# A change to a kernel

A Trainium2 kernel in raw Bass. Each change is traced through the code before it is run; then its result is given, and at the end why.

## The inputs

From the reference program:

~~~python
kernel_name = 'mk_seq_preln_d1_jaxref_r4_6a69b6'
~~~

The reference program's inputs, by name, type and shape:

~~~text
L0_attn_x: float32 [2, 1024, 512]
L0_attn_w_qkv: float32 [512, 1536]
L0_attn_w_out: float32 [512, 512]
L0_attn_decay_param: float32 [16]
L0_ffn_gate_w: float32 [512, 8]
L0_ffn_w_gate: float32 [8, 512, 352]
L0_ffn_w_up: float32 [8, 512, 352]
L0_ffn_w_down: float32 [8, 352, 512]
L0_ffn_sw_gate: float32 [512, 704]
L0_ffn_sw_up: float32 [512, 704]
L0_ffn_sw_down: float32 [704, 512]
~~~

## The kernel

This version passes the check below. Parts that the changes do not touch are left out, as marked.

~~~python
from contextlib import ExitStack
import concourse.bass as bass
from concourse import mybir
P = 128
F32 = mybir.dt.float32
F32R = mybir.dt.float32r
I32 = mybir.dt.int32
U32 = mybir.dt.uint32
ALU = mybir.AluOpType
ACT = mybir.ActivationFunctionType
AX_X = mybir.AxisListType.X
LN_EPS = 1e-5
DEN_EPS = 1e-6
def preln_decay_attention_moe(nc, x, w_qkv, w_out, decay, gate_w, w_gate, w_up, w_down,
                              sw_gate, sw_up, sw_down, out):
    B, S, D = x.shape
    T = B * S
    HEADS = decay.shape[0]
    DH = D // HEADS
    E, _, F = w_gate.shape
    KC = D // P
    NT = T // P
    BLK = 512
    TPB = BLK // P
    NB = T // BLK
    BPS = S // BLK
    HALVES = sw_gate.shape[1] // F
    assert HALVES == 2 and NT % 4 == 0 and D == BLK
    FROWS = [min(P, F - P * c) for c in range((F + P - 1) // P)]
    FC = len(FROWS)
    TOPK = 2
    JOBS = (TOPK * T - E) // P + E
    JOBS -= 1 if (TOPK * T + E * (P - 1)) // P < JOBS else 0
    JW = JOBS + JOBS % 2
# ... lines 35 to 37 left out
    with ExitStack() as ctx:
        def sb(name, shape, dt=F32, stack=ctx):
            return stack.enter_context(nc.sbuf_tensor(name, shape, dt))
        def psum(name, shape, dt=F32, stack=ctx):
            return stack.enter_context(nc.psum_tensor(name, shape, dt))
        def sem(name):
            return ctx.enter_context(nc.semaphore(name))
        ident = sb("ident", [P, P])
        gw = sb("gw", [P, KC, E])
        logits = sb("logits", [P, NT, E])
# ... lines 48 to 69 left out
        xn = asb("xn", [P, D])
# ... lines 71 to 84 left out
        at_l = asb("at_l", [P, KC, BLK], F32R)
        x2 = asb("x2", [P, 2, D])
        xn2 = asb("xn2", [P, 2, D])
        xn2T = asb("xn2T", [P, KC, P])
# ... lines 89 to 94 stand in the diff
        x_job = msb("x_job", [P, 2, D])
        xT = msb("xT", [P, 2, KC, P])
        silu = msb("silu", [P, 2, F])
# ... lines 98 to 113 stand in the diff
        row_b = msb("row_b", [P, NT])
        tab_a = msb("tab_a", [P, NT, E])
        score = msb("score", [P, NT, E])
        top = msb("top", [P, NT, 8])
        top_i = msb("top_i", [P, NT, 8], U32)
        top_f = msb("top_f", [P, TOPK, NT])
        pick = msb("pick", [P, TOPK, NT, E])
        picked = msb("picked", [P, NT, E])
        count = msb("count", [P, E, NT])
        upto = msb("upto", [P, E, NT])
        base = msb("base", [P, E, NT])
        slot_e = msb("slot_e", [P, NT, E])
        jobs_f = msb("jobs_f", [P, E])
        jobs_i = msb("jobs_i", [P, E], I32)
        jobs_end = msb("jobs_end", [P, E])
        jobs_beg = msb("jobs_beg", [P, E])
        slot_f = msb("slot_f", [P, TOPK, NT])
        slot_i = msb("slot_i", [P, TOPK * NT], I32)
        slot_ji = msb("slot_ji", [P, TOPK * NT], I32)
        slot_pi = msb("slot_pi", [P, TOPK * NT], I32)
        slot_j = msb("slot_j", [P, TOPK * NT])
        slot_p = msb("slot_p", [P, TOPK * NT])
        hot_p = msb("hot_p", [P, 2, P])
        hot_j = msb("hot_j", [P, 2, 2, JW])
        past = msb("past", [P, JW, E])
        job_ef = msb("job_ef", [P, JW])
        job_e = msb("job_e", [P, JW], I32)
        job_tok1 = msb("job_tok1", [P, JW])
        job_pad = msb("job_pad", [P, JW])
        job_tok = msb("job_tok", [P, JW], I32)
        job_w = msb("job_w", [P, JW])
        idx_in = msb("idx_in", [P, 2], I32)
# ... lines 146 to 148 left out
        turn = psum("turn", [P, KC, P], stack=pa)
        RING = 5
        ring = [psum(f"ring{i}", [P, BLK], stack=pa) for i in range(RING)]
        ps_den = psum("ps_den", [P, BLK], stack=pa)
        ps_gate = psum("ps_gate", [P, NT, 4 * E], stack=pa)
        pa.close()
        pm = ExitStack()
# ... lines 156 to 177 stand in the diff
        v_item = lambda n, c: items[(n, c, "v")]
        release = []
        def bank(eng, freed_by, value):
            m = len(release)
# ... lines 182 to 190 left out
        def _(pe):
            def split_product(ps, pairs):
# ... lines 193 to 195 left out
                for i, (a, b) in enumerate(steps):
                    ins = pe.matmul(ps, a, b, start=(i == 0), stop=(i == len(steps) - 1))
                return ins
# ... lines 199 to 202 left out
            def turn_x1(t):
# ... lines 204 to 206 left out
                for k in chunks:
                    ins = pe.transpose(turn[:, k, :], xn[:, k * P:(k + 1) * P], ident[:, :])
                ins.then_inc(s["turned1"], 1)
            def project(n, c, z):
# ... lines 211 to 213 left out
                ps = bank(pe, freed, i + 1)
                pairs = []
                for k in chunks:
                    cols = slice(z * D + c * P, z * D + (c + 1) * P)
                    pairs.append(((wq_h[:, k, cols], wq_l[:, k, cols]), (xnT_h[:, n % 2, k, :], xnT_l[:, n % 2, k, :])))
                split_product(ps[:, :], pairs).then_inc(s[name + "_mm"], 1)
# ... lines 220 to 226 left out
            def expand(n):
                pe.wait_ge(s["rden_s"], n + 1)
                for c in chunks:
                    items[(n, c, "ex")] = len(release)
                    ps = bank(pe, "a_s", n * KC + c + 1)
                    pe.matmul(ps[:, :], of_head[:, c, :], rden[:, :], start=True, stop=True).then_inc(s["ex_mm"], 1)
            def output(n, j):
# ... lines 234 to 237 left out
                ps = bank(pe, "x2_s", n * TPB + j + 1)
                tok = slice(j * P, (j + 1) * P)
                split_product(ps[:, :], [((at_h[:, k, tok], at_l[:, k, tok]), (wo_h[:, k, :], wo_l[:, k, :]))
                                         for k in chunks]).then_inc(s["out_mm"], 1)
            def turn_x2(t):
# ... lines 243 to 245 left out
                for k in chunks:
                    ins = pe.transpose(turn[:, k, :], xn2[:, t % 2, k * P:(k + 1) * P], ident[:, :])
                ins.then_inc(s["turned2"], 1)
            def gate(t):
# ... lines 250 to 252 left out
                for k in chunks:
                    ins = pe.matmul(ps_gate[:, t, 0:E], xn2T[:, k, :], gw[:, k, :], start=(k == 0),
                                    stop=(k == KC - 1))
                ins.then_inc(s["gate_mm"], 1)
# ... lines 257 to 311 left out
            gate((NB - 1) * TPB - 1)
            expand(NB - 1)
            for j in range(TPB):
                output(NB - 1, j)
# ... lines 316 to 339 stand in the diff
                    pe.wait_ge(s["hidT_s"], u)
# ... lines 341 to 418 stand in the diff
                if t >= 2:
                    sp.wait_ge(s["xn1"], t - 1)
                sp.dma_start(x_in[:, t % 2, :], xf[t * P:(t + 1) * P, :]).then_inc(s[f"xl{t % 2}"], 16)
            def load_res(t):
# ... lines 423 to 432 left out
            for k in chunks:
# ... lines 434 to 438 left out
            for c in chunks:
                if c == 0:
                    sp.wait_ge(s["w_lo"], KC)
                sp.dma_start(w_raw[:, 0:D], w_out[c * P:(c + 1) * P, :]).then_inc(s["w_out_in"], 16)
                sp.wait_ge(s["w_lo"], KC + c + 1)
            sp.dma_start(gw[:, :, :], gate_w.rearrange("(k p) e -> p k e", p=P)).then_inc(s["gw_in"], 16)
# ... lines 445 to 457 left out
            shared = [(sg[:, :, :], sw_gate.rearrange("(k p) f -> p k f", p=P)),
                      (su[:, :, :], sw_up.rearrange("(k p) f -> p k f", p=P))]
            for h in range(HALVES):
                r0 = h * F
                full = (FC - 1) * P
                shared += [(sd[:, h, 0:FC - 1, :], sw_down[r0:r0 + full, :].rearrange("(c p) d -> p c d", p=P)),
                           (sd[0:FROWS[-1], h, FC - 1, :], sw_down[r0 + full:r0 + F, :])]
            def load_job_x(t):
                if t >= 2:
                    sp.wait_ge(s["turned_x"], t - 1)
                sp.dma_start(x_job[:, t % 2, :], xn2_d[t * P:(t + 1) * P, :]).then_inc(s[f"xin{t % 2}"], 16)
            load_job_x(0)
            load_job_x(1)
            for dst, src in shared:
                sp.dma_start(dst, src).then_inc(s["shared_in"], 16)
            for e in range(E):
                full = (FC - 1) * P
                sp.dma_start(wg[:, e], w_gate[e].rearrange("(k p) f -> p k f", p=P)).then_inc(s["routed_in"], 16)
                sp.dma_start(wu[:, e], w_up[e].rearrange("(k p) f -> p k f", p=P)).then_inc(s["routed_in"], 16)
                sp.dma_start(wd[:, e, 0:FC - 1, :], w_down[e, 0:full, :].rearrange("(c p) d -> p c d", p=P))\
                  .then_inc(s["routed_in"], 16)
                sp.dma_start(wd[0:FROWS[-1], e, FC - 1, :], w_down[e, full:F, :]).then_inc(s["routed_in"], 16)
            for t in range(2, NT):
# ... lines 481 to 488 stand in the diff
            def const(ins):
                step[0] += 1
                ins.then_inc(s["cst_a"], 1)
                pool.wait_ge(s["cst_a"], step[0])
            def band(ap, pattern, base, mult):
                const(pool.affine_select(out=ap, in_=ap, compare_op=ALU.is_ge, fill=0.0, base=base,
                                         pattern=pattern, channel_multiplier=mult))
            for g in range(P // DH):
                pool.dma_start(dec[g * DH:(g + 1) * DH, :], bass.AP(decay.tensor, g, [[0, DH], [P // DH, KC]]),
                               allow_slow_non_contiguous=True).then_inc(s["dec_in"], 16)
            const(pool.memset(ident[:, :], 0.0))
            const(pool.affine_select(out=ident[:, :], in_=ident[:, :], compare_op=ALU.not_equal, fill=1.0,
                                     base=0, pattern=[[-1, P]], channel_multiplier=1))
            const(pool.memset(neg_half[:, :], -0.5))
            pool.nop().then_inc(s["consts"], 1)
            def rstd_of(mv, ve, rs, gate, value, got, done):
                pool.wait_ge(s[gate], value)
                pool.tensor_scalar(ve, mv, LN_EPS, None, ALU.add).then_inc(s[got], 1)
# ... lines 507 to 517 left out
            for ap, pat in ((head_of, [[P, KC], [-DH, HEADS]]),):
                const(pool.memset(ap[:, :, :], 1.0))
                band(ap[:, :, :], pat, 0, 1)
                band(ap[:, :, :], [[-a, b] for a, b in pat], DH - 1, -1)
            const(pool.memset(of_head[:, :, :], 1.0))
# ... lines 523 to 537 left out
            const(pool.memset(zeros[:, :], 0.0))
            for ap in (out, xn2_d):
                for a in range(8):
                    pool.dma_start(ap[T:ROWS, a * (D // 8):(a + 1) * (D // 8)], zeros[:, :])\
                        .then_inc(s["pad_out"], 16)
            const(pool.memset(ones[:, :], 1.0))
            const(pool.memset(tri[:, :], 1.0))
            band(tri[:, :], [[1, P]], -1, -1)
# ... lines 546 to 554 stand in the diff
                return s[f"yo{(t - 1) % 2}"], 16 * ((t - 1) // 2 + 1)
            def add_shared(t):
# ... lines 557 to 563 stand in the diff
                pool.wait_ge(s["idxg_s"], seen)
                pool.wait_ge(s["turned_x"], free)
                pool.indirect_dma_start(x_job[:, b, :], None, xn2_d[:, :],
                                        bass.IndirectOffsetOnAxis(idx_in[:, b:b + 1], 0))\
                    .then_inc(s[f"gin{b}"], 16)
            def scatter(r, b):
                pool.wait_ge(s[f"yo{1 - b}"], 16 * (NT // 2) + 8 * (r + b))
                pool.tensor_copy(idx_out[:, b:b + 1], job_tok[:, bass.ds(r, 1)]).then_inc(s["idxs_s"], 1)
                seen, ready = pool.to_reg(r + 1), pool.to_reg(NT + r + 1)
                pool.wait_ge(s["x2_out0"], 8 * NT)
                pool.wait_ge(s["idxs_s"], seen)
# ... lines 575 to 597 stand in the diff
            act.activation(dec[:, :], dec[:, :], ACT.Exp, scale=-1.0).then_inc(s["dec_e"], 1)
            def hi_x(t):
                act.wait_ge(s["turned1"], t + 1)
                if t >= 2 * TPB:
                    act.wait_ge(s["q_mm"], KC * (t // TPB - 1))
                n, j = t // TPB, t % TPB
                act.copy(xnT_h[:, n % 2, :, j * P:(j + 1) * P], turn[:, :, :]).then_inc(s["hi1"], 1)
            def hi_w(k):
                if k < KC:
                    act.wait_ge(s["w_in"], 16 * (k + 1))
                    act.copy(wq_h[:, k, :], w_raw[:, :]).then_inc(s["w_hi"], 1)
                else:
                    act.wait_ge(s["w_out_in"], 16 * (k - KC + 1))
                    act.copy(wo_h[:, k - KC, :], w_raw[:, 0:D]).then_inc(s["w_hi"], 1)
# ... lines 612 to 621 left out
            def hi_a(n, c):
# ... lines 623 to 626 left out
                act.copy(at_h[:, c, :], num[:, n % 2, c, :]).then_inc(s["ah_s"], 1)
            def move_xn2T(t):
# ... lines 629 to 631 left out
                act.copy(xn2T[:, :, :], turn[:, :, :]).then_inc(s["xn2T_s"], 1)
# ... lines 633 to 642 left out
            for n in blocks:
# ... lines 644 to 653 left out
                if n:
                    for c in chunks:
# ... lines 656 to 668 left out
            for c in chunks:
                hi_a(NB - 1, c)
            for t in range((NB - 1) * TPB, NT):
                move_xn2T(t)
            def move_xT(t, b):
# ... lines 674 to 680 stand in the diff
            def move_y(t, b, first=False):
# ... lines 682 to 711 stand in the diff
            def link(ins):
                loc[0] += 1
                ins.then_inc(s["d_route"], 1)
                dve.wait_ge(s["d_route"], loc[0])
            dve.wait_ge(s["dec_e"], 1)
            dve.tensor_scalar(dec[:, :], dec[:, :], 1.0, None, ALU.add).then_inc(s["dec_1"], 1)
            dve.wait_ge(s["dec_1"], 1)
            dve.reciprocal(dec[:, :], dec[:, :]).then_inc(s["dec_ok"], 1)
# ... lines 720 to 727 left out
            def norm_x(t):
# ... lines 729 to 733 left out
                dve.tensor_scalar(xn[:, :], x_in[:, b, :], mean_var[:, b, 0:1], rstd[:, b:b + 1],
                                  ALU.subtract, ALU.mult).then_inc(s["xn1"], 1)
            def lo_x(t):
                n, j = t // TPB, t % TPB
                at = (slice(None), n % 2, slice(None), slice(j * P, (j + 1) * P))
# ... lines 739 to 741 left out
            def lo_w(k):
# ... lines 743 to 746 left out
                else:
                    dve.tensor_tensor(wo_l[:, k - KC, :], w_raw[:, 0:D], wo_h[:, k - KC, :].bitcast(F32),
                                      ALU.subtract).then_inc(s["w_lo"], 1)
            def states(n, c):
# ... lines 751 to 757 left out
                dve.scalar_tensor_tensor(out=phi_k[:, :], in0=exp_z[:, 0, :], scalar=1.0, in1=relu_z[:, 0, :],
                                         op0=ALU.min, op1=ALU.add).then_inc(s["phik_s"], 1)
# ... lines 760 to 766 left out
                dve.tensor_tensor_scan(run_k[:, :], dcol, phi_k[:, :], 0.0 if start else carry[:, 0, c:c + 1],
                                       ALU.mult, ALU.add).then_inc(s["sk_s"], 1)
                dve.wait_ge(s["kv_s"], i + 1)
                dve.tensor_tensor_scan(run_kv[:, :], dcol, kv[:, :], 0.0 if start else carry[:, 1, c:c + 1],
                                       ALU.mult, ALU.add).then_inc(s["skv_s"], 1)
# ... lines 772 to 906 left out
            norm_2(NT - 1)
            dve.wait_ge(s["gate_mm"], NT)
            dve.tensor_copy(logits[:, :, :], ps_gate[:, :, 0:E]).then_inc(s["logit_s"], 1)
# ... lines 910 to 989 stand in the diff
            def weigh_y(r, b):
# ... lines 991 to 1021 stand in the diff
        'L0_ffn_w_up', 'L0_ffn_w_down', 'L0_ffn_sw_gate', 'L0_ffn_sw_up', 'L0_ffn_sw_down']
def kernel(**inputs):
    import numpy as _np
# ... lines 1025 to 1033 left out
    B, S, D = inputs['L0_attn_x'].shape
    args.append(nc.dram_tensor("out_dram", (B * S + 128, D), _mybir.dt.float32, kind="ExternalOutput").ap())
    preln_decay_attention_moe(nc, *args)
    r = _run(nc, [arrays], core_ids=[0])
    return r.results[0]["out_dram"][:B * S].reshape(B, S, D)
~~~

## The check

Each version is built for the chip and then run in the instruction-level simulator with its race detector on. The run must end, and the outputs must be finite and agree with the reference within bounds. A version can fail by a data race, a semaphore race, a deadlock, NaN or inf, wrong values, a read of memory that it has not written, or a refusal by the build. The simulator fills memory that was never written with NaN and refuses most reads of bytes that still belong to an earlier tile.

## Change 1, to the kernel above

~~~diff
--- before.py
+++ after.py
@@ -89,6 +89,9 @@
         attn.close()
         moe = ExitStack()
         msb = lambda name, shape, dt=F32: sb(name, shape, dt, moe)
+        sg = msb("sg", [P, KC, HALVES * F])
+        su = msb("su", [P, KC, HALVES * F])
+        sd = msb("sd", [P, HALVES, FC, D])
         wg = msb("wg", [P, E, KC, F])
         wu = msb("wu", [P, E, KC, F])
         wd = msb("wd", [P, E, FC, D])
@@ -98,16 +101,14 @@
         hid = msb("hid", [P, 2, F])
         hidT = msb("hidT", [P, 2, FC, P])
         y_job = msb("y_job", [P, 2, D])
-        sg = msb("sg", [P, KC, HALVES * F])
-        su = msb("su", [P, KC, HALVES * F])
-        sd = msb("sd", [P, HALVES, FC, D])
         tri = msb("tri", [P, P])
         ones = msb("ones", [P, P])
         zeros = msb("zeros", [P, D // 8])
         iota_e = msb("iota_e", [P, E])
         iota_j = msb("iota_j", [P, JW])
         iota_p = msb("iota_p", [P, P])
-        token_1 = msb("token_1", [P, NT])
+        token_1 = msb("token_1", [P, TOPK, NT])
+        choice_w = msb("choice_w", [P, TOPK, NT])
         spare = msb("spare", [P, 1])
         not_first = msb("not_first", [P, E, NT])
         row_a = msb("row_a", [P, NT])
@@ -156,22 +157,26 @@
         turn_x = psum("turn_x", [P, KC, P], stack=pm)
         turn_h = psum("turn_h", [P, 4, P], stack=pm)
         ps_g = [psum(f"ps_g{i}", [P, 512], stack=pm) for i in range(2)]
-        ps_y = [psum(f"ps_y{i}", [P, D], stack=pm) for i in range(2)]
         ps_u = [psum(f"ps_u{i}", [P, 512], stack=pm) for i in range(2)]
+        ps_y = psum("ps_y", [P, D], stack=pm)
+        ps_rt = psum("ps_rt", [P, 512], stack=pm)
         pm.close()
         names = """w_in w_out_in w_hi w_lo consts dec_in dec_e dec_1 dec_ok gw_in xl0 xl1 stat1 var1 veps1 rstd1
             xn1 turned1 hi1 lo1 k_mm v_mm q_mm k_act q_act phik_s kv_s sk_s skv_s carry_s phiq_s qk_s num_s
             den_mm den_max rden_s ex_mm a_s ah_s al_s out_mm xr0 xr1 x2_s stat2 var2 veps2 rstd2_s xn2_s
             turned2 xn2T_s gate_mm logit_s x2_out0 x2_out1 xn2_out0 xn2_out1 pad_out cst_a cst_b
-            shared_in routed_in d_route rt_exp rt_exp_in rank_mm picked_s hot_s acc_mm tables_s
-            xin0 xin1 gin0 gin1 turned_x xT_s gu_mm silu_s hid_s turned_h hidT_s y_mm y_s idxg_s idxs_s yo0 yo1""".split()
+            shared_in routed_in d_route rt_exp rt_exp_in picked_s hot_s route_mm tables_s
+            xin0 xin1 gin0 gin1 turned_x xT_s g_mm u_mm silu_s hid_s turned_h hidT_s y_mm y_s idxg_s idxs_s yo0 yo1""".split()
         s = {n: sem(n) for n in names}
         block = ctx.enter_context(nc.Block())
         blocks = range(NB)
         chunks = range(KC)
-        ps_rank, ps_acc = ps_g[0], ps_g[1]
+        ps_rank, ps_acc = ps_rt[:, 0:2 * P], ps_rt[:, 2 * P:2 * P + 2 * JW]
         SHARED_DMAS = 2 + 2 * HALVES
         ROUTED_DMAS = 4 * E
+        FIRST_TABLE = 4
+        LAST_TABLE = FIRST_TABLE + TOPK * NT // 4 - 1
+        assert JOBS % 2 == 1 and FIRST_TABLE % 2 == 0 and LAST_TABLE % 2 == 1 and LAST_TABLE < NT - 3
         items = {}
         k_item = lambda n, c: items[(n, c, "k")]
         q_item = lambda n, c: items[(n, c, "q")]
@@ -316,24 +321,30 @@
             for t in range((NB - 1) * TPB, NT):
                 turn_x2(t)
                 gate(t)
-            def turn_job(t, b, first=False, routed=None):
-                if routed is None:
-                    pe.wait_ge(s[f"xin{b}"], 8 * (t - b) + 16)
-                else:
-                    pe.wait_ge(s[f"gin{b}"], 8 * (routed - b) + 16)
+            def turn_job(t, b, sem_in, n_in, first=False):
+                pe.wait_ge(s[f"{sem_in}{b}"], 8 * (n_in - b) + 16)
                 if not first:
                     pe.wait_ge(s["xT_s"], t)
                 for k in chunks:
                     ins = pe.transpose(turn_x[:, k, :], x_job[:, b, k * P:(k + 1) * P], ident[:, :])
                 ins.then_inc(s["turned_x"], 1)
-            def gate_up(u, b, t, tb, w_g, w_u, first=False):
+            def turn_tile(t, b, first=False):
+                turn_job(t, b, "xin", t, first)
+            def turn_gathered(r, b):
+                turn_job(NT + r, b, "gin", r)
+            def gate_product(u, b, t, tb, w, first=False):
                 pe.wait_ge(s["xT_s"], t + 1)
                 if not first:
+                    pe.wait_ge(s["silu_s"], u - 1)
+                for k in chunks:
+                    ins = pe.matmul(ps_g[b][:, 0:F], xT[:, tb, k, :], w(k), start=(k == 0), stop=(k == KC - 1))
+                ins.then_inc(s["g_mm"], 1)
+            def up_product(u, b, tb, w, first=False):
+                if not first:
                     pe.wait_ge(s["hid_s"], u - 1)
-                for ps, w in ((ps_g[b], w_g), (ps_u[b], w_u)):
-                    for k in chunks:
-                        ins = pe.matmul(ps[:, 0:F], xT[:, tb, k, :], w(k), start=(k == 0), stop=(k == KC - 1))
-                ins.then_inc(s["gu_mm"], 1)
+                for k in chunks:
+                    ins = pe.matmul(ps_u[b][:, 0:F], xT[:, tb, k, :], w(k), start=(k == 0), stop=(k == KC - 1))
+                ins.then_inc(s["u_mm"], 1)
             def turn_hidden(u, b, first=False):
                 pe.wait_ge(s["hid_s"], u + 1)
                 if not first:
@@ -341,78 +352,105 @@
                 for c, rows in enumerate(FROWS):
                     ins = pe.transpose(turn_h[0:rows, c, :], hid[:, b, c * P:c * P + rows], ident[:, :])
                 ins.then_inc(s["turned_h"], 1)
-            def down(u, b, t, tb, w_d, start, stop, first=False):
+            def down_product(u, b, t, w, start, stop, first=False):
                 pe.wait_ge(s["hidT_s"], u + 1)
                 if start and not first:
-                    pe.wait_ge(s["y_s"], t - 1)
+                    pe.wait_ge(s["y_s"], t)
                 for c, rows in enumerate(FROWS):
-                    ins = pe.matmul(ps_y[tb][:, :], hidT[0:rows, b, c, :], w_d(c, rows),
+                    ins = pe.matmul(ps_y[:, :], hidT[0:rows, b, c, :], w(c, rows),
                                     start=(start and c == 0), stop=(stop and c == FC - 1))
                 if stop:
                     ins.then_inc(s["y_mm"], 1)
-            def gate_up_shared(u, half, t, tb, first=False):
+            def shared_unit(half):
                 cols = slice(half * F, (half + 1) * F)
-                gate_up(u, half, t, tb, lambda k: sg[:, k, cols], lambda k: su[:, k, cols], first)
-            def down_shared(u, half, t, tb, first=False, first_y=False):
-                turn_hidden(u, half, first)
-                down(u, half, t, tb, lambda c, rows: sd[0:rows, half, c, :], half == 0, half == 1, first_y)
-            def gate_up_routed(r, b):
+                return lambda k: sg[:, k, cols], lambda k: su[:, k, cols]
+            def routed_unit(r):
                 e = pe.value_load(job_e[0:1, bass.ds(r, 1)], min_val=0, max_val=E - 1)
-                gate_up(HALVES * NT + r, b, NT + r, b, lambda k: wg[:, e, k, :], lambda k: wu[:, e, k, :])
-                return e
-            def down_routed(r, b):
-                e = pe.value_load(job_e[0:1, bass.ds(r, 1)], min_val=0, max_val=E - 1)
-                u = HALVES * NT + r
-                turn_hidden(u, b)
-                down(u, b, NT + r, b, lambda c, rows: wd[0:rows, e, c, :], True, True)
+                return lambda k: wg[:, e, k, :], lambda k: wu[:, e, k, :]
             def rank_tokens():
                 pe.wait_ge(s["picked_s"], 1)
-                pe.matmul(ps_rank[:, 0:P], tri[:, :], picked[:, :, :].rearrange("p t e -> p (t e)"),
-                          start=True, stop=True)
-                pe.matmul(ps_rank[:, P:2 * P], ones[:, :], picked[:, :, :].rearrange("p t e -> p (t e)"),
-                          start=True, stop=True).then_inc(s["rank_mm"], 1)
-            def slot_tables():
-                n = TOPK * NT
-                for m in range(n):
-                    pe.wait_ge(s["hot_s"], m + 1)
-                    pe.matmul(ps_acc[:, 0:2 * JW], hot_p[:, m % 2, :], hot_j[:, m % 2].rearrange("p a j -> p (a j)"),
-                              start=(m == 0), stop=(m == n - 1)).then_inc(s["acc_mm"], 1)
-            pe.wait_ge(s["logit_s"], 1)
-            turn_job(0, 0, True)
-            pe.wait_ge(s["cst_b"], 1)
-            rank_tokens()
-            slot_tables()
+                flat = picked[:, :, :].rearrange("p t e -> p (t e)")
+                pe.matmul(ps_rank[:, 0:P], tri[:, :], flat, start=True, stop=True).then_inc(s["route_mm"], 1)
+                pe.matmul(ps_rank[:, P:2 * P], ones[:, :], flat, start=True, stop=True).then_inc(s["route_mm"], 1)
+            def table_product(m, b, start=False, stop=False):
+                pe.wait_ge(s["hot_s"], m + 1)
+                pe.matmul(ps_acc[:, :], hot_p[:, b, :], hot_j[:, b].rearrange("p a j -> p (a j)"),
+                          start=start, stop=stop).then_inc(s["route_mm"], 1)
+            def tile_steps(t, b, routing, first=False, last=False):
+                u = 2 * t
+                gate_w, up_w = shared_unit(1)
+                gate_product(u + 1, 1, t, b, gate_w, first)
+                turn_hidden(u, 0, first)
+                up_product(u + 1, 1, b, up_w, first)
+                if last:
+                    turn_gathered(0, 1 - b)
+                else:
+                    turn_tile(t + 1, 1 - b)
+                down_product(u, 0, t, lambda c, rows: sd[0:rows, 0, c, :], True, False, first)
+                routing(0)
+                if last:
+                    gate_w, up_w = routed_unit(0)
+                else:
+                    gate_w, up_w = shared_unit(0)
+                gate_product(u + 2, 0, t + 1, 1 - b, gate_w)
+                turn_hidden(u + 1, 1)
+                up_product(u + 2, 0, 1 - b, up_w)
+                if last:
+                    turn_gathered(1, b)
+                down_product(u + 1, 1, t, lambda c, rows: sd[0:rows, 1, c, :], False, True)
+                routing(1)
+            no_routing = lambda half: None
+            turn_tile(0, 0, True)
             pe.wait_ge(s["shared_in"], 16 * SHARED_DMAS)
+            gate_w, up_w = shared_unit(0)
+            gate_product(0, 0, 0, 0, gate_w, True)
+            up_product(0, 0, 0, up_w, True)
+            tile_steps(0, 0, no_routing, first=True)
+            tile_steps(1, 1, lambda half: rank_tokens() if half == 0 else None)
+            tile_steps(2, 0, no_routing)
+            tile_steps(3, 1, no_routing)
+            def open_tables(half):
+                for j in range(2):
+                    table_product(2 * half + j, j, start=(half == 0 and j == 0))
+            def close_tables(half):
+                for j in range(2):
+                    m = TOPK * NT - 4 + 2 * half + j
+                    table_product(m, j, stop=(half == 1 and j == 1))
+            tile_steps(FIRST_TABLE, 0, open_tables)
+            tile_steps(FIRST_TABLE + 1, 1, lambda half: [table_product(4 + 2 * half + j, j) for j in range(2)])
+            with pe.Fori(FIRST_TABLE // 2 + 1, LAST_TABLE // 2) as i:
+                for b in range(2):
+                    t = 2 * i + b
+                    tile_steps(t, b, lambda half: [table_product(4 * (t - FIRST_TABLE) + 2 * half + j, j)
+                                                   for j in range(2)])
+            tile_steps(LAST_TABLE - 1, 0, lambda half: [table_product(TOPK * NT - 8 + 2 * half + j, j)
+                                                        for j in range(2)])
+            tile_steps(LAST_TABLE, 1, close_tables)
+            with pe.Fori((LAST_TABLE + 1) // 2, NT // 2 - 1) as i:
+                for b in range(2):
+                    tile_steps(2 * i + b, b, no_routing)
+            tile_steps(NT - 2, 0, no_routing)
+            pe.wait_ge(s["routed_in"], 16 * ROUTED_DMAS)
             pe.wait_ge(s["tables_s"], 1)
-            gate_up_shared(0, 0, 0, 0, True)
-            def two_tiles(i, first=False, last=False):
-                u, t = 4 * i, 2 * i
-                gate_up_shared(u + 1, 1, t, 0, first)
-                down_shared(u, 0, t, 0, first, first)
-                turn_job(t + 1, 1)
-                gate_up_shared(u + 2, 0, t + 1, 1)
-                down_shared(u + 1, 1, t, 0)
-                gate_up_shared(u + 3, 1, t + 1, 1)
-                down_shared(u + 2, 0, t + 1, 1, False, first)
-                if not last:
-                    turn_job(t + 2, 0)
-                    gate_up_shared(u + 4, 0, t + 2, 0)
-                    down_shared(u + 3, 1, t + 1, 1)
-            two_tiles(0, first=True)
-            with pe.Fori(1, NT // 2 - 1) as i:
-                two_tiles(i)
-            two_tiles(NT // 2 - 1, last=True)
-            pe.wait_ge(s["routed_in"], 16 * ROUTED_DMAS)
-            turn_job(NT, 0, routed=0)
-            gate_up_routed(0, 0)
-            down_shared(2 * NT - 1, 1, NT - 1, 1)
-            with pe.Fori(0, JOBS // 2) as i:
-                for b in range(2):
-                    r = 2 * i + b
-                    turn_job(NT + r + 1, 1 - b, routed=r + 1)
-                    gate_up_routed(r + 1, 1 - b)
-                    down_routed(r, b)
-            down_routed(JOBS - 1, 0)
+            tile_steps(NT - 1, 1, no_routing, last=True)
+            def job_step(r, b, ahead=2):
+                u = HALVES * NT + r
+                if ahead >= 1:
+                    gate_w, up_w = routed_unit(r + 1)
+                    gate_product(u + 1, 1 - b, NT + r + 1, 1 - b, gate_w)
+                turn_hidden(u, b)
+                if ahead >= 1:
+                    up_product(u + 1, 1 - b, 1 - b, up_w)
+                if ahead >= 2:
+                    turn_gathered(r + 2, b)
+                e = pe.value_load(job_e[0:1, bass.ds(r, 1)], min_val=0, max_val=E - 1)
+                down_product(u, b, NT + r, lambda c, rows: wd[0:rows, e, c, :], True, True)
+            with pe.Fori(0, (JOBS - 3) // 2) as i:
+                job_step(2 * i, 0)
+                job_step(2 * i + 1, 1)
+            job_step(JOBS - 3, 0)
+            job_step(JOBS - 2, 1, ahead=1)
+            job_step(JOBS - 1, 0, ahead=0)
         @block.sync
         def _(sp):
             def load_x(t):
@@ -481,8 +519,6 @@
                 load_job_x(t)
             for q in range(2):
                 sp.wait_ge(s[f"yo{q}"], 16 * ((NT + JOBS - 1 - q) // 2 + 1))
-        SHARED_DMAS = 2 + 2 * HALVES
-        ROUTED_DMAS = 4 * E
         @block.gpsimd
         def _(pool):
             step = [0]
@@ -546,9 +582,9 @@
             const(pool.memset(not_first[:, :, :], 1.0))
             const(pool.memset(not_first[:, :, 0:1], 0.0))
             for ap, pat, b0, mult in ((iota_e, [[1, E]], 0, 0), (iota_j, [[1, JW]], 0, 0),
-                                      (iota_p, [[1, P]], 0, 0), (token_1, [[P, NT]], 1, 1),
+                                      (iota_p, [[1, P]], 0, 0), (token_1, [[0, TOPK], [P, NT]], 1, 1),
                                       (spare, [[0, 1]], T + 1, 1)):
-                const(pool.iota(ap[:, :], pattern=pat, base=b0, channel_multiplier=mult,
+                const(pool.iota(ap[:], pattern=pat, base=b0, channel_multiplier=mult,
                                 allow_small_or_imprecise_dtypes=True))
             pool.nop().then_inc(s["cst_b"], 1)
             def prev_out(t):
@@ -557,7 +593,9 @@
                 pool.wait_ge(s["y_s"], t + 1)
                 pool.dma_start(out[t * P:(t + 1) * P, :], y_job[:, t % 2, :], accum_op=ALU.add)\
                     .then_inc(s[f"yo{t % 2}"], 16)
-            def gather(r, b):
+            def gather(r, b, first=False):
+                if not first:
+                    pool.wait_ge(s[f"gin{b}"], 8 * (r - b))
                 pool.tensor_copy(idx_in[:, b:b + 1], job_tok[:, bass.ds(r, 1)]).then_inc(s["idxg_s"], 1)
                 seen, free = pool.to_reg(r + 1), pool.to_reg(NT + r - 1)
                 pool.wait_ge(s["xn2_out0"], 8 * NT)
@@ -575,23 +613,22 @@
                 pool.wait_ge(s["y_s"], ready)
                 pool.indirect_dma_start(out[:, :], bass.IndirectOffsetOnAxis(idx_out[:, b:b + 1], 0),
                                         y_job[:, b, :], None, compute_op=ALU.add).then_inc(s[f"yo{b}"], 16)
-            for t in range(NT - 2):
+            AHEAD = 4
+            for t in range(NT - AHEAD + 1):
                 add_shared(t)
             pool.wait_ge(s["tables_s"], 1)
             pool.wait_ge(s["pad_out"], 16 * 16)
-            gather(0, 0)
-            gather(1, 1)
-            add_shared(NT - 2)
-            add_shared(NT - 1)
-            with pool.Fori(0, JOBS // 2 - 1) as i:
+            for r in range(AHEAD):
+                gather(r, r % 2, first=r < 2)
+                if r < AHEAD - 1:
+                    add_shared(NT - AHEAD + 1 + r)
+            with pool.Fori(0, (JOBS - AHEAD) // 2) as i:
                 for b in range(2):
-                    gather(2 * i + b + 2, b)
+                    gather(2 * i + b + AHEAD, b)
                     scatter(2 * i + b, b)
-            r = 2 * (JOBS // 2 - 1)
-            gather(r + 2, 0)
-            scatter(r, 0)
-            scatter(r + 1, 1)
-            scatter(r + 2, 0)
+            gather(JOBS - 1, 0)
+            for r in range(JOBS - AHEAD - 1, JOBS):
+                scatter(r, r % 2)
         @block.scalar
         def _(act):
             act.wait_ge(s["dec_in"], 16 * (P // DH))
@@ -674,7 +711,7 @@
                 act.wait_ge(s["turned_x"], t + 1)
                 act.copy(xT[:, b], turn_x[:, :, :]).then_inc(s["xT_s"], 1)
             def gate_silu(u, b, first=False):
-                act.wait_ge(s["gu_mm"], u + 1)
+                act.wait_ge(s["g_mm"], u + 1)
                 if not first:
                     act.wait_ge(s["hid_s"], u - 1)
                 act.activation(silu[:, b, :], ps_g[b][:, 0:F], ACT.Silu).then_inc(s["silu_s"], 1)
@@ -682,30 +719,34 @@
                 act.wait_ge(s["y_mm"], t + 1)
                 if not first:
                     act.wait_ge(s[f"yo{b}"], 8 * (t - b))
-                act.copy(y_job[:, b, :], ps_y[b][:, :]).then_inc(s["y_s"], 1)
+                act.copy(y_job[:, b, :], ps_y[:, :]).then_inc(s["y_s"], 1)
             act.wait_ge(s["gate_mm"], NT)
             stores_done(act)
             move_xT(0, 0)
             act.wait_ge(s["rt_exp_in"], 1)
             act.activation(tab_a[:, :, :], tab_a[:, :, :], ACT.Exp).then_inc(s["rt_exp"], 1)
-            def two_tiles(i, first=False):
-                u, t = 4 * i, 2 * i
-                gate_silu(u + 1, 1, first)
-                move_xT(t + 1, 1)
-                gate_silu(u + 2, 0)
-                move_y(t, 0, first)
-                gate_silu(u + 3, 1)
-                move_xT(t + 2, 0)
-                gate_silu(u + 4, 0)
-                move_y(t + 1, 1, first)
+            def tile_steps(t, b, first=False, first_y=False, last=False):
+                gate_silu(2 * t + 1, 1, first)
+                move_xT(t + 1, 1 - b)
+                gate_silu(2 * t + 2, 0)
+                if last:
+                    move_xT(t + 2, b)
+                move_y(t, b, first_y or first)
             gate_silu(0, 0, True)
-            two_tiles(0, first=True)
-            with act.Fori(1, NT // 2) as i:
-                two_tiles(i)
-            with act.Fori(0, JOBS // 2) as i:
-                for b in (1, 2):
-                    move_xT(NT + 2 * i + b, b % 2)
-                    gate_silu(HALVES * NT + 2 * i + b, b % 2)
+            tile_steps(0, 0, first=True)
+            tile_steps(1, 1, first_y=True)
+            with act.Fori(1, NT // 2 - 1) as i:
+                for b in range(2):
+                    tile_steps(2 * i + b, b)
+            tile_steps(NT - 2, 0)
+            tile_steps(NT - 1, 1, last=True)
+            with act.Fori(0, (JOBS - 3) // 2) as i:
+                for b in range(2):
+                    gate_silu(HALVES * NT + 2 * i + b + 1, 1 - b)
+                    move_xT(NT + 2 * i + b + 2, b)
+            gate_silu(HALVES * NT + JOBS - 2, 1)
+            move_xT(NT + JOBS - 1, 0)
+            gate_silu(HALVES * NT + JOBS - 1, 0)
         @block.vector
         def _(dve):
             loc = [0]
@@ -910,80 +951,90 @@
             stores_done(dve)
             dve.wait_ge(s["logit_s"], 1)
             wide = lambda ap: ap.unsqueeze(2).broadcast_to([P, NT, E])
-            link(dve.tensor_reduce(row_a[:, :], logits[:, :, :], AX_X, ALU.max))
-            dve.tensor_tensor(tab_a[:, :, :], logits[:, :, :], wide(row_a[:, :]), ALU.subtract)\
-                .then_inc(s["rt_exp_in"], 1)
-            dve.wait_ge(s["rt_exp"], 1)
-            link(dve.tensor_reduce(row_a[:, :], tab_a[:, :, :], AX_X, ALU.add))
-            link(dve.reciprocal(row_b[:, :], row_a[:, :]))
-            link(dve.tensor_tensor(score[:, :, :], tab_a[:, :, :], wide(row_b[:, :]), ALU.mult))
-            for t in range(NT):
-                ins = dve.max(top[:, t, :], score[:, t, :])
-            link(ins)
-            for t in range(NT):
-                ins = dve.max_index(top_i[:, t, :], top[:, t, :], score[:, t, :])
-            link(ins)
-            dve.wait_ge(s["cst_b"], 1)
-            link(dve.tensor_copy(top_f[:, :, :], top_i[:, :, 0:TOPK].rearrange("p t k -> p k t")))
-            over_t = iota_e[:, :].unsqueeze(1).broadcast_to([P, NT, E])
-            for k in range(TOPK):
-                ins = dve.tensor_tensor(pick[:, k], wide(top_f[:, k, :]), over_t, ALU.is_equal)
-            link(ins)
-            dve.tensor_tensor(picked[:, :, :], pick[:, 0], pick[:, 1], ALU.add).then_inc(s["picked_s"], 1)
-            dve.wait_ge(s["rank_mm"], 1)
-            ranks = ps_rank[:, 0:P].rearrange("p (t e) -> p t e", e=E)
-            totals = ps_rank[:, P:2 * P].rearrange("p (t e) -> p e t", e=E)
-            link(dve.tensor_copy(count[:, :, :], totals))
-            flat = lambda ap: ap.rearrange("p e t -> p (e t)")
-            link(dve.tensor_tensor_scan(flat(upto[:, :, :]), flat(not_first[:, :, :]), flat(count[:, :, :]), 0.0,
-                                        ALU.mult, ALU.add))
-            link(dve.tensor_scalar(jobs_i[:, :], upto[:, :, NT - 1], float(P - 1), None, ALU.add))
-            link(dve.tensor_scalar(jobs_i[:, :], jobs_i[:, :], 7, None, ALU.arith_shift_right))
-            link(dve.tensor_copy(jobs_f[:, :], jobs_i[:, :]))
-            link(dve.tensor_tensor_scan(jobs_end[:, :], ones[:, 0:E], jobs_f[:, :], 0.0, ALU.mult, ALU.add))
-            link(dve.tensor_tensor(jobs_beg[:, :], jobs_end[:, :], jobs_f[:, :], ALU.subtract))
-            link(dve.tensor_tensor(base[:, :, :], upto[:, :, :], count[:, :, :], ALU.subtract))
-            link(dve.tensor_scalar(jobs_beg[:, :], jobs_beg[:, :], float(P), None, ALU.mult))
-            link(dve.tensor_tensor(base[:, :, :], base[:, :, :],
-                                   jobs_beg[:, :].unsqueeze(2).broadcast_to([P, E, NT]), ALU.add))
-            link(dve.tensor_tensor(slot_e[:, :, :], ranks, base[:, :, :].rearrange("p e t -> p t e"), ALU.add))
-            for k in range(TOPK):
-                link(dve.tensor_tensor(tab_a[:, :, :], slot_e[:, :, :], pick[:, k], ALU.mult))
-                link(dve.tensor_reduce(slot_f[:, k, :], tab_a[:, :, :], AX_X, ALU.add))
-            link(dve.tensor_copy(slot_i[:, :], slot_f[:, :, :].rearrange("p k t -> p (k t)")))
-            link(dve.tensor_scalar(slot_ji[:, :], slot_i[:, :], 7, None, ALU.arith_shift_right))
-            link(dve.tensor_scalar(slot_pi[:, :], slot_i[:, :], P - 1, None, ALU.bitwise_and))
-            link(dve.tensor_copy(slot_j[:, :], slot_ji[:, :]))
-            link(dve.tensor_copy(slot_p[:, :], slot_pi[:, :]))
-            link(dve.tensor_tensor(past[:, :, :], iota_j[:, :].unsqueeze(2).broadcast_to([P, JW, E]),
-                                   jobs_end[:, :].unsqueeze(1).broadcast_to([P, JW, E]), ALU.is_ge))
-            link(dve.tensor_reduce(job_ef[:, :], past[:, :, :], AX_X, ALU.add))
-            link(dve.tensor_scalar(job_e[:, :], job_ef[:, :], float(E - 1), None, ALU.min))
-            for m in range(TOPK * NT):
-                k, t = m // NT, m % NT
-                if m >= 2:
-                    dve.wait_ge(s["acc_mm"], m - 1)
-                dve.tensor_scalar(hot_p[:, m % 2, :], iota_p[:, :], slot_p[:, m:m + 1], None, ALU.is_equal)
-                dve.tensor_scalar(hot_j[:, m % 2, 0, :], iota_j[:, :], slot_j[:, m:m + 1], token_1[:, t:t + 1],
+            def softmax_in():
+                link(dve.tensor_reduce(row_a[:, :], logits[:, :, :], AX_X, ALU.max))
+                dve.tensor_tensor(tab_a[:, :, :], logits[:, :, :], wide(row_a[:, :]), ALU.subtract)\
+                    .then_inc(s["rt_exp_in"], 1)
+            def softmax_out():
+                dve.wait_ge(s["rt_exp"], 1)
+                link(dve.tensor_reduce(row_a[:, :], tab_a[:, :, :], AX_X, ALU.add))
+                link(dve.reciprocal(row_b[:, :], row_a[:, :]))
+                link(dve.tensor_tensor(score[:, :, :], tab_a[:, :, :], wide(row_b[:, :]), ALU.mult))
+            def best_two():
+                for t in range(NT):
+                    ins = dve.max(top[:, t, :], score[:, t, :])
+                link(ins)
+            def best_experts():
+                for t in range(NT):
+                    ins = dve.max_index(top_i[:, t, :], top[:, t, :], score[:, t, :])
+                link(ins)
+            def picks():
+                dve.wait_ge(s["cst_b"], 1)
+                dve.tensor_copy(choice_w[:, :, :], top[:, :, 0:TOPK].rearrange("p t k -> p k t"))
+                link(dve.tensor_copy(top_f[:, :, :], top_i[:, :, 0:TOPK].rearrange("p t k -> p k t")))
+                over_t = iota_e[:, :].unsqueeze(1).broadcast_to([P, NT, E])
+                for k in range(TOPK):
+                    ins = dve.tensor_tensor(pick[:, k], wide(top_f[:, k, :]), over_t, ALU.is_equal)
+                link(ins)
+                dve.tensor_tensor(picked[:, :, :], pick[:, 0], pick[:, 1], ALU.add).then_inc(s["picked_s"], 1)
+            def first_slots():
+                dve.wait_ge(s["route_mm"], 2)
+                totals = ps_rank[:, P:2 * P].rearrange("p (t e) -> p e t", e=E)
+                link(dve.tensor_copy(count[:, :, :], totals))
+                flat = lambda ap: ap.rearrange("p e t -> p (e t)")
+                link(dve.tensor_tensor_scan(flat(upto[:, :, :]), flat(not_first[:, :, :]), flat(count[:, :, :]), 0.0,
+                                            ALU.mult, ALU.add))
+                link(dve.tensor_scalar(jobs_i[:, :], upto[:, :, NT - 1], float(P - 1), None, ALU.add))
+                link(dve.tensor_scalar(jobs_i[:, :], jobs_i[:, :], 7, None, ALU.arith_shift_right))
+                link(dve.tensor_copy(jobs_f[:, :], jobs_i[:, :]))
+                link(dve.tensor_tensor_scan(jobs_end[:, :], ones[:, 0:E], jobs_f[:, :], 0.0, ALU.mult, ALU.add))
+                link(dve.tensor_tensor(jobs_beg[:, :], jobs_end[:, :], jobs_f[:, :], ALU.subtract))
+                link(dve.tensor_tensor(base[:, :, :], upto[:, :, :], count[:, :, :], ALU.subtract))
+                link(dve.tensor_scalar(jobs_beg[:, :], jobs_beg[:, :], float(P), None, ALU.mult))
+                link(dve.tensor_tensor(base[:, :, :], base[:, :, :],
+                                       jobs_beg[:, :].unsqueeze(2).broadcast_to([P, E, NT]), ALU.add))
+            def slots():
+                ranks = ps_rank[:, 0:P].rearrange("p (t e) -> p t e", e=E)
+                link(dve.tensor_tensor(slot_e[:, :, :], ranks, base[:, :, :].rearrange("p e t -> p t e"), ALU.add))
+                for k in range(TOPK):
+                    link(dve.tensor_tensor(tab_a[:, :, :], slot_e[:, :, :], pick[:, k], ALU.mult))
+                    link(dve.tensor_reduce(slot_f[:, k, :], tab_a[:, :, :], AX_X, ALU.add))
+                link(dve.tensor_copy(slot_i[:, :], slot_f[:, :, :].rearrange("p k t -> p (k t)")))
+                link(dve.tensor_scalar(slot_ji[:, :], slot_i[:, :], 7, None, ALU.arith_shift_right))
+                link(dve.tensor_scalar(slot_pi[:, :], slot_i[:, :], P - 1, None, ALU.bitwise_and))
+                link(dve.tensor_copy(slot_j[:, :], slot_ji[:, :]))
+                link(dve.tensor_copy(slot_p[:, :], slot_pi[:, :]))
+            def job_experts():
+                link(dve.tensor_tensor(past[:, :, :], iota_j[:, :].unsqueeze(2).broadcast_to([P, JW, E]),
+                                       jobs_end[:, :].unsqueeze(1).broadcast_to([P, JW, E]), ALU.is_ge))
+                link(dve.tensor_reduce(job_ef[:, :], past[:, :, :], AX_X, ALU.add))
+                link(dve.tensor_scalar(job_e[:, :], job_ef[:, :], float(E - 1), None, ALU.min))
+            token_m = token_1[:, :, :].rearrange("p k t -> p (k t)")
+            weight_m = choice_w[:, :, :].rearrange("p k t -> p (k t)")
+            def one_hots(m, b):
+                at = bass.ds(m, 1)
+                dve.wait_ge(s["route_mm"], m + 1)
+                dve.tensor_scalar(hot_p[:, b, :], iota_p[:, :], slot_p[:, at], None, ALU.is_equal)
+                dve.tensor_scalar(hot_j[:, b, 0, :], iota_j[:, :], slot_j[:, at], token_m[:, at],
                                   ALU.is_equal, ALU.mult)
-                dve.tensor_scalar(hot_j[:, m % 2, 1, :], iota_j[:, :], slot_j[:, m:m + 1], top[:, t, k:k + 1],
+                dve.tensor_scalar(hot_j[:, b, 1, :], iota_j[:, :], slot_j[:, at], weight_m[:, at],
                                   ALU.is_equal, ALU.mult).then_inc(s["hot_s"], 1)
-            dve.wait_ge(s["acc_mm"], TOPK * NT)
-            link(dve.tensor_copy(job_tok1[:, :], ps_acc[:, 0:JW]))
-            link(dve.tensor_copy(job_w[:, :], ps_acc[:, JW:2 * JW]))
-            link(dve.tensor_scalar(job_pad[:, :], job_tok1[:, :], 0.0, spare[:, 0:1], ALU.is_equal, ALU.mult))
-            dve.scalar_tensor_tensor(out=job_tok[:, :], in0=job_tok1[:, :], scalar=-1.0, in1=job_pad[:, :],
-                                     op0=ALU.add, op1=ALU.add).then_inc(s["tables_s"], 1)
-            dve.wait_ge(s["tables_s"], 1)
+            def tables():
+                dve.wait_ge(s["route_mm"], 2 + TOPK * NT)
+                link(dve.tensor_copy(job_tok1[:, :], ps_acc[:, 0:JW]))
+                link(dve.tensor_copy(job_w[:, :], ps_acc[:, JW:2 * JW]))
+                link(dve.tensor_scalar(job_pad[:, :], job_tok1[:, :], 0.0, spare[:, 0:1], ALU.is_equal, ALU.mult))
+                dve.scalar_tensor_tensor(out=job_tok[:, :], in0=job_tok1[:, :], scalar=-1.0, in1=job_pad[:, :],
+                                         op0=ALU.add, op1=ALU.add).then_inc(s["tables_s"], 1)
+                dve.wait_ge(s["tables_s"], 1)
             def hidden(u, b, first=False):
                 dve.wait_ge(s["silu_s"], u + 1)
+                dve.wait_ge(s["u_mm"], u + 1)
                 if not first:
                     dve.wait_ge(s["turned_h"], u - 1)
                 dve.tensor_tensor(hid[:, b, :], ps_u[b][:, 0:F], silu[:, b, :], ALU.mult).then_inc(s["hid_s"], 1)
             def move_hidT(u, b):
                 dve.wait_ge(s["turned_h"], u + 1)
-                for c, rows in enumerate(FROWS):
-                    pass
                 dve.tensor_copy(hidT[:, b, 0:FC - 1, :], turn_h[:, 0:FC - 1, :])
                 dve.tensor_copy(hidT[0:FROWS[-1], b, FC - 1, :], turn_h[0:FROWS[-1], FC - 1, :])\
                     .then_inc(s["hidT_s"], 1)
@@ -991,31 +1042,33 @@
                 t = NT + r
                 dve.wait_ge(s["y_mm"], t + 1)
                 dve.wait_ge(s[f"yo{b}"], 8 * (t - b))
-                dve.tensor_scalar(y_job[:, b, :], ps_y[b][:, :], job_w[:, bass.ds(r, 1)], None, ALU.mult)\
+                dve.tensor_scalar(y_job[:, b, :], ps_y[:, :], job_w[:, bass.ds(r, 1)], None, ALU.mult)\
                     .then_inc(s["y_s"], 1)
-            def four(u, first=False):
-                hidden(u + 1, 1, first)
-                move_hidT(u, 0)
-                hidden(u + 2, 0)
-                move_hidT(u + 1, 1)
-                hidden(u + 3, 1)
-                move_hidT(u + 2, 0)
+            def unit_step(u, b, first=False):
+                move_hidT(u, b)
+                hidden(u + 1, 1 - b, first)
+            def tile_steps(t, routing, first=False):
+                for half in range(HALVES):
+                    unit_step(2 * t + half, half, first and half == 0)
+                    routing(half)
+            softmax_in()
+            softmax_out()
+            best_two()
             hidden(0, 0, True)
-            four(0, True)
-            with dve.Fori(1, NT // 2) as i:
-                hidden(4 * i, 0)
-                move_hidT(4 * i - 1, 1)
-                four(4 * i)
+            tile_steps(0, lambda half: best_experts() if half == 0 else picks(), first=True)
+            tile_steps(1, lambda half: first_slots() if half == 1 else None)
+            tile_steps(2, lambda half: slots() if half == 0 else job_experts())
+            tile_steps(3, lambda half: None)
+            with dve.Fori(FIRST_TABLE, LAST_TABLE + 1) as t:
+                tile_steps(t, lambda half: [one_hots(4 * t - 4 * FIRST_TABLE + 2 * half + j, j) for j in range(2)])
+            tile_steps(LAST_TABLE + 1, lambda half: tables() if half == 0 else None)
+            with dve.Fori(LAST_TABLE + 2, NT) as t:
+                tile_steps(t, lambda half: None)
             R0 = HALVES * NT
-            hidden(R0, 0)
-            move_hidT(R0 - 1, 1)
             with dve.Fori(0, JOBS // 2) as i:
-                hidden(R0 + 2 * i + 1, 1)
-                move_hidT(R0 + 2 * i, 0)
-                weigh_y(2 * i, 0)
-                hidden(R0 + 2 * i + 2, 0)
-                move_hidT(R0 + 2 * i + 1, 1)
-                weigh_y(2 * i + 1, 1)
+                for b in range(2):
+                    unit_step(R0 + 2 * i + b, b)
+                    weigh_y(2 * i + b, b)
             move_hidT(R0 + JOBS - 1, 0)
             weigh_y(JOBS - 1, 0)
 _INS = ['L0_attn_x', 'L0_attn_w_qkv', 'L0_attn_w_out', 'L0_attn_decay_param', 'L0_ffn_gate_w', 'L0_ffn_w_gate',
~~~

### Trace

1. Hunks in order.
- `sg/su/sd` move to the front of the `moe` stack; `token_1` grows to [P,2,NT]; `choice_w` is new.
- PSUM: one `ps_y`, new `ps_rt`; still 8 banks (turn_x, turn_h, 2 ps_g, 2 ps_u, ps_y, ps_rt).
- Semaphores: `gu_mm` becomes `g_mm`/`u_mm`; `rank_mm`/`acc_mm` merge into `route_mm`.
- `ps_rank` and `ps_acc` share `ps_rt`; FIRST_TABLE, LAST_TABLE.
- PE: gate/up split, routing interleaved with tiles, new job loop; `logit_s`, `cst_b` waits removed.
- Pool: 3-D iota, `gin` wait in gather, AHEAD=4.
- ACT: new `tile_steps` and job loop.
- DVE: routing cut into functions, `one_hots` with dynamic index, `unit_step`.

2. Sizes. `picked` flattened fills `ps_rank[:, 0:P]`, so NT·E=128; `dve.max` over E suggests E=8, NT=16, T=2048. JOBS=(4096−8)//128+8=39; (4096+1016)//128=39 is not below 39, so JOBS=39, JW=40. LAST_TABLE=4+8−1=11; odd, 11<13, the assert holds. `ps_acc` is columns 256:336 of 512. PE loops: Fori(3,5) covers tiles 6–9, Fori(6,7) tiles 12–13; with the explicit tiles all of 0–15 are covered.

3. Do ACT's `move_y` calls cover all jobs? ACT does t=0..15; DVE `weigh_y` does r=0..38. `y_s` totals 55, matching the scatter wait NT+r+1.

4. Removed `pe.wait_ge(logit_s,1)`. `ps_gate` is the eighth tensor of stack `pa` (turn, 5 ring, ps_den, ps_gate), unless lines 146–148 add more; `ps_rt` is the eighth of `pm`. The first PE write to `ps_rt` is `rank_tokens`, behind `picked_s`, which DVE raises after `dve.wait_ge(logit_s,1)`. That alias is ordered. `turn_x` aliases `turn`: the transposes follow `gate(NT−1)`, whose waits on `xn2T` are left out. `ps_g[0]`, `ps_u` alias ring banks; their last readers produce x2, upstream of `gate_mm`; `ps_y` aliases `ps_den`, read upstream too. `gate_product(0)` waits `xT_s>=1`, and ACT's `move_xT(0,0)` follows `gate_mm>=NT` and `stores_done`. Closed as far as printed.

5. Removed `pe.wait_ge(cst_b,1)`: `tri`, `ones` are read in `rank_tokens` after `picked_s`; `picks()` opens with `dve.wait_ge(cst_b,1)`. Ordered through DVE.

6. Does `turn_tile(0,0,True)` or the `sg` load hit live attention bytes? The SP waits before `load_job_x(0)` (445–457) are left out; the loads follow them whatever the layout. Pool constants sit at the same offsets as before, since sg/su/sd only swap place below `tri`; tensors after `token_1` shift by 192 B.

7. Deadlock on tile 0? PE: gate(0), up(0), gate(1) (first), `turn_hidden(0)` needs `hid_s>=1`. DVE: softmax_in, softmax_out (`rt_exp` from ACT after `move_xT(0,0)`), best_two, `hidden(0)` needs `silu_s>=1`, `u_mm>=1`: met. PE up(1), `turn_tile(1)` needs `xT_s>=1`; `down(0)` needs `hidT_s>=1` from `move_hidT(0)`, DVE's next. DVE `hidden(1)` needs silu(1), ACT's next. PE gate(2) needs `xT_s>=2`, `silu_s>=1`; `turn_hidden(1)` needs hid 2. DVE `hidden(2)` waits `u_mm>=3`, which follows turn_hidden(1); fine. `picks()` then raises `picked_s`. PE `down(2)` waits `y_s>=1`: `move_y(0)` follows silu(2) and `y_mm>=1`. Tile 1 routing(0) runs `rank_tokens`; DVE `first_slots` comes after hidden(4). No cycle.

8. Single `ps_y`: `down_product` start waits `y_s>=t`, so move_y(t−1) has read it. At r=0, t=16 waits 16, all from ACT. DVE's first `y_s` increment needs `y_mm>=17`, which needs 16 first; increments stay ordered.

9. `xT[:,b]` overwrite. `move_xT(t+1,1−b)` waits `turned_x>=t+2`; the readers of that slot, gate/up of tile t−1, precede the transposes on PE. The Trainium skill, "TensorE: Matmul & The Clock Gate", states matmuls complete in program order. Last tile: `turn_gathered(1,b)` comes after `up_product(u+1,1,b)`. In `job_step(r)`, the turn of r+2 overwrites slot b, read by gate/up of r in the previous step. Closed in the same way. `silu[b]` waits `hid_s>=u−1`; `ps_g[b]` waits `silu_s>=u−1`; `ps_u[b]` waits `hid_s>=u−1`.

10. `hidT[b]` overwrite by `move_hidT(u)` waits `turned_h>=u+1`; down(u−2) precedes turn_hidden(u) on PE in both loops. Ordered.

11. `route_mm` counts. Rank gives 2; product m completes at m+3. `one_hots(m)` overwrites slot j, read by product m−2, complete at m+1: the wait `route_mm>=m+1` matches. `tables` waits 34=2+32. Deadlock: DVE tile 4 half 0 makes hot 0,1 after hidden(9); PE needs them after down(8); half 1 makes hot 2,3 needing route 3,4, given. `tables()` after hidden(25), PE product 31 at end of tile 11: met.

12. Bank conflict in `ps_rt`? DVE reads `ps_rank` in `first_slots`, `slots` after `route_mm>=2`; PE's first table product waits `hot_s>=1`, raised after those linked reads. `start=True` on product 0 clears bits, not data ("PSUM — Partial Sum Buffer" in the Trainium skill), and no other group opens in that bank until product 31. Both rank matmuls are single groups.

13. `choice_w` copy has no increment, but the linked `top_f` copy follows on DVE and many linked ops precede `one_hots`. `top` was linked in `best_two`. `tab_a` rewrite in `slots` follows `rt_exp`. `job_e` is read by `value_load` after `tables_s`.

14. Pool order. `add_shared` 0..12, `tables_s`, gather 0 waits `turned_x>=15`; is that enough? Slot 0 last held tile 14, turned at count 15. SP's load of tile 14 is complete by then. Gather 1 waits 16 (tile 15 turned in PE tile 14). add_shared(13), (14) need `y_s` 14, 15: reached without gathers beyond 0. Order: g0,a13,g1,a14,g2,a15,g3. PE tile 15 needs g0, g1; a14 needs y_s 15, after PE tile 14. g2 waits `gin0>=16`, `turned_x>=17`. a15 needs `y_s>=16`: ACT move_xT(17) after turn_gathered(1): met. Loop: gather(r+4) waits `turned_x>=NT+r+3`, turn of job r+2, in job_step(r) before down(r), whose wait `y_s>=NT+r` needs weigh_y(r−1), needing `yo` of scatter r−3, issued earlier. job_step(r) needs gather r+2, issued before scatter r−2. No cycle. Loop covers gathers 4..37, scatters 0..33; tail gather 38, scatters 34..38.

15. `gin{b}` sharing: gather r waits 8(r−b), the previous gather on b complete; this also frees `idx_in[b]`. One DMA in flight per semaphore. Scatter r=0 waits `yo1>=128`; r=1 waits `yo0>=144`: previous store done.

16. ACT job loop: Fori(0,18) gives silu for jobs 1..36, xT for 2..37; tail silu 37 (b=1), xT 38, silu 38. Against PE: gate(r+1) needs xT of r+1, moved the step before; turn r+2 waits `xT_s>=NT+r+2`, met. Counts agree.

17. Build risk: register-indexed pointer scalars on DVE (`slot_p[:, at]`, two in one op, all fp32), register waits on PE, `value_load` registers. The Trainium skill does not say how many dynamic operands or registers the builder allows. SBUF growth is 192 B; the total cannot be formed.

18. Weighing. No printed fault was found. The riskiest new access is the PE accumulation into `ps_acc` beside DVE reads of `ps_rank` in one bank, closed by `pe.wait_ge(s["hot_s"], m + 1)`. Residual risk lies in builder limits and the left-out waits behind the removed `logit_s` wait. The forecast is a pass.

Verdict before the run: it passes the check (chance of passing: 62 in 100).

### Result

The version passed the check.

## Why change 1 passed

A near version failed with a data race:

~~~text
RaceCondition: Single-core race (core 0)
WRITE(idx_in) without proper synchronization with prior op READ(idx_in) that updates gin0 to 16, but this WRITE only waited on gin0 >= 0.
Prior Instruction I-2991 :  PL DMACopy out=[dt.float32@x_job_set:[[1024, 128], [1, 512]]] in=[dt.float32@xn2_scratch_set:[[512, 2176], [1, 512]], dt.int32@idx_in_set:[[2, 128], [1, 1]], R[Pool_last_index_2989]] queue=qPoolDynamic mode=Copy oob_is_err=True cce_op=AluOpType.bypass single_packet=False ant_dge_precooked=False  update:S[gin0]+=16
Current Instruction I-3007 :  PL TensorCopy out=[dt.int32@idx_in_set:[[2, 128], [1, 1]]] in=[dt.int32@job_tok_set+2:[[40, 128], [1, 1]]]  update:S[idxg_s]++1
~~~

From that version to this one:

~~~diff
--- before.py
+++ after.py
@@ -594,5 +594,7 @@
                 pool.dma_start(out[t * P:(t + 1) * P, :], y_job[:, t % 2, :], accum_op=ALU.add)\
                     .then_inc(s[f"yo{t % 2}"], 16)
-            def gather(r, b):
+            def gather(r, b, first=False):
+                if not first:
+                    pool.wait_ge(s[f"gin{b}"], 8 * (r - b))
                 pool.tensor_copy(idx_in[:, b:b + 1], job_tok[:, bass.ds(r, 1)]).then_inc(s["idxg_s"], 1)
                 seen, free = pool.to_reg(r + 1), pool.to_reg(NT + r - 1)
@@ -618,5 +620,5 @@
             pool.wait_ge(s["pad_out"], 16 * 16)
             for r in range(AHEAD):
-                gather(r, r % 2)
+                gather(r, r % 2, first=r < 2)
                 if r < AHEAD - 1:
                     add_shared(NT - AHEAD + 1 + r)
~~~

The weak place is `idx_in`, two columns reused by every `gather`. With `AHEAD = 4` the Pool order is gathers 0, 1, 2 with `add_shared` 13 and 14 between them. Gather 2 rewrites column 0, which gather 0's indirect DMA reads. The near version's message names that pair: I-3007 copies `job_tok_set+2` into `idx_in` having "only waited on gin0 >= 0", against I-2991, which raises `gin0` to 16. The `turned_x` wait stands after the copy, so it cannot guard it. The last `y_s` wait before it, `y_s` ≥ 15, needs no gather.

`pool.wait_ge(s[f"gin{b}"], 8 * (r - b))` closes it: for r=2, b=0 it waits for 16. `first=r < 2` exempts the first use of each column.

The rule comes from the message: the DMA reads the indices until its completion increment. The Trainium skill, "DMA: Bandwidth & Descriptors", likewise treats only the full 16 as completion. It does not say when the chip reads the index column; not run.

The original kernel lacked this wait. There gather 2 followed `add_shared(NT - 1)`, which waits `y_s` ≥ 16. That count came from the last `down_shared`, issued after `turn_job(NT, 0, routed=0)` had waited `gin0` ≥ 16.

The trace in hindsight. Step 15 decided it: the `gin{b}` wait "also frees `idx_in[b]`". It gave that one clause and did not note that the deeper prefetch had removed the old ordering through `y_s`. Step 18 ranked the `ps_rt` bank as the riskiest access, whereas the near version broke at `idx_in`.

Step 2 inferred E=8 and NT=16; the message's 2176 rows and row length 40 agree with T=2048 and JW=40. Step 4 rested on an assumed PSUM allocation order and left-out waits; step 6 rested on left-out SP waits. The pass settles those, and step 17's builder doubts, for the build and simulator only.

To carry over. When indirect gathers are issued further ahead, check each rewrite of the index buffer for a wait on the completion semaphore of the DMA that last read it, placed before the rewrite. An ordering that came through another engine's waits may no longer hold.
